# Rescheduling of the start-up work: value-tile splitting, value scale, LayerNorm statistics and the early load of the second x block

A Trainium2 kernel in raw Bass, reviewed for correctness before it was run.

## The reference

~~~python
import numpy as np
import jax
import jax.numpy as jnp
def _softmax(x, axis=-1):
    return jax.nn.softmax(x, axis=axis)
def _gelu(x):
    return jax.nn.gelu(x, approximate=True)
def _silu(x):
    return jax.nn.silu(x)
def _sigmoid(x):
    return jax.nn.sigmoid(x)
def _layernorm(x, axis=-1, eps=1e-05):
    m = jnp.mean(x, axis=axis, keepdims=True)
    v = jnp.var(x, axis=axis, keepdims=True)
    return (x - m) / jnp.sqrt(v + eps)
def _scatter_add(tgt, idx, src, axis=0):
    return tgt.at[idx].add(src)
def _segment_sum(src, seg, n):
    return jax.ops.segment_sum(src, seg, n)
kernel_name = 'mk_adj_preln_d1_adj_r2_b2a7dd'
def setup_inputs(seed: int=0):
    np.random.seed(seed)
    _w = jnp.asarray
    def _rec_inputs():
        import jax
        import jax.numpy as jnp
        _gk = jax.random.key(seed)
        x = 7.22e-05 + 1 * jax.random.normal(jax.random.fold_in(_gk, 1), (4096, 512), jnp.float32)
        _a = jax.random.bernoulli(jax.random.fold_in(_gk, 2), 0.00195312, (4096, 4096))
        _a = jnp.logical_or(_a, jnp.swapaxes(_a, -1, -2))
        _a = jnp.logical_or(_a, jnp.eye(4096, dtype=bool))
        _af = _a.astype(jnp.float32)
        adj = _af
        return (x, adj)
    x, adj = _rec_inputs()
    def _L0_gnn_setup():
        import jax, jax.numpy as jnp
        import numpy as np
        N = 4096
        D = 512
        key = jax.random.key(seed)
        ks = jax.random.split(key, 13)
        w_scale = 1.0 / np.sqrt(D)
        inp = {'query': jax.random.normal(ks[0], (N, D), dtype=jnp.float32), 'key': jax.random.normal(ks[1], (N, D), dtype=jnp.float32), 'value': jax.random.normal(ks[2], (N, D), dtype=jnp.float32), 'adj_matrix': jax.random.randint(ks[3], (N, N), 0, 2).astype(jnp.float32), 'Wq': jax.random.normal(ks[4], (D, D), dtype=jnp.float32) * w_scale, 'bq': jax.random.normal(ks[5], (D,), dtype=jnp.float32) * 0.01, 'Wk': jax.random.normal(ks[6], (D, D), dtype=jnp.float32) * w_scale, 'bk': jax.random.normal(ks[7], (D,), dtype=jnp.float32) * 0.01, 'Wv': jax.random.normal(ks[8], (D, D), dtype=jnp.float32) * w_scale, 'bv': jax.random.normal(ks[9], (D,), dtype=jnp.float32) * 0.01, 'Wm': jax.random.normal(ks[10], (D, D), dtype=jnp.float32) * w_scale, 'bm': jax.random.normal(ks[11], (D,), dtype=jnp.float32) * 0.01}
        return inp
    _L0_gnn_all = _L0_gnn_setup()
    _L0_gnn_in = {k: v for k, v in _L0_gnn_all.items() if k in ('key', 'value', 'Wq', 'bq', 'Wk', 'bk', 'Wv', 'bv', 'Wm', 'bm')}
    del _L0_gnn_all
    return {'x': x, 'adj': adj, 'L0_gnn_key': _L0_gnn_in['key'], 'L0_gnn_value': _L0_gnn_in['value'], 'L0_gnn_Wq': _L0_gnn_in['Wq'], 'L0_gnn_bq': _L0_gnn_in['bq'], 'L0_gnn_Wk': _L0_gnn_in['Wk'], 'L0_gnn_bk': _L0_gnn_in['bk'], 'L0_gnn_Wv': _L0_gnn_in['Wv'], 'L0_gnn_bv': _L0_gnn_in['bv'], 'L0_gnn_Wm': _L0_gnn_in['Wm'], 'L0_gnn_bm': _L0_gnn_in['bm']}
def reference(x, adj, L0_gnn_key, L0_gnn_value, L0_gnn_Wq, L0_gnn_bq, L0_gnn_Wk, L0_gnn_bk, L0_gnn_Wv, L0_gnn_bv, L0_gnn_Wm, L0_gnn_bm):
    import jax
    import jax.numpy as jnp
    def _L0_gnn_ref(query, key, value, adj_matrix, Wq, bq, Wk, bk, Wv, bv, Wm, bm):
        import jax, jax.numpy as jnp
        import numpy as np
        N = 4096
        D = 512
        q = query @ Wq.T + bq
        k = key @ Wk.T + bk
        v = value @ Wv.T + bv
        scale = q.shape[0] ** 0.5
        scores = jnp.einsum('nd,md->nm', q, k) / scale
        adj_scores = scores * adj_matrix
        adj_scores = jnp.where(jnp.abs(adj_scores) < 1e-05, -1000000000.0, adj_scores)
        prob = jax.nn.softmax(adj_scores, axis=-1)
        x = jnp.einsum('nm,md->nd', prob, v)
        return x @ Wm.T + bm
    h = jnp.maximum(_layernorm(x, axis=-1), 0.0)
    x = x + _L0_gnn_ref(h, L0_gnn_key, L0_gnn_value, adj, L0_gnn_Wq, L0_gnn_bq, L0_gnn_Wk, L0_gnn_bk, L0_gnn_Wv, L0_gnn_bv, L0_gnn_Wm, L0_gnn_bm)
    return x
_drawn_inputs = setup_inputs
def setup_inputs(seed=0):
    import zlib
    import numpy as np
    out = dict(_drawn_inputs(seed))
    spreads = {}
    factors = {'L0_gnn_bq': 64.0, 'L0_gnn_bk': 64.0, 'L0_gnn_bv': 6.089, 'L0_gnn_bm': 5.69}
    for name, (base, spread) in spreads.items():
        noise = np.random.default_rng([zlib.crc32(name.encode()), seed]).standard_normal(out[name].shape)
        drawn = base * np.exp(spread * noise) if base else spread * noise
        out[name] = jnp.asarray(drawn.astype(out[name].dtype))
    for name, factor in factors.items():
        out[name] = (out[name] * factor).astype(out[name].dtype)
    return out
~~~

## The kernel before

This version passed the check below.

Parts that the change does not touch are left out, as marked.

~~~python
import concourse.bass as bass
from concourse import mybir
from contextlib import ExitStack
def adjacency_attention(nc, x, adj, key, value, Wq, bq, Wk, bk, Wv, bv, Wm, bm, out):
    fp32 = mybir.dt.float32
    fp16 = mybir.dt.float16
    bf16 = mybir.dt.bfloat16
    i32 = mybir.dt.int32
    ALU = mybir.AluOpType
    ACT = mybir.ActivationFunctionType
    X = mybir.AxisListType.X
    ABSMAX = bass.bass_isa.ReduceOp.absmax
    P = 128
    N, D = x.shape
    M = key.shape[0]
    ND = D // P
    CW = 512
    CM = CW // P
    NC = M // CW
    NB = N // P
    STEPS = NB * NC
    PASS = 2 * NC
    NPASS = STEPS // PASS
    LAG_T = 9
    LAG_V = 10
    NPAIR = NC // 2
    ADJ_SLOTS = 4
    EPS = 1e-5
    ROOT = float(N) ** 0.5
    TOP = 8192.0
    PSCALE = 16384.0
    EXPONENT = 0x7F800000
    assert ROOT == 64.0 and NC == 8 and N % (2 * P) == 0 and M % CW == 0 and D == 4 * P
    ctx = ExitStack()
    with ctx:
        def sb(name, shape, dt=fp32):
            return ctx.enter_context(nc.sbuf_tensor(name, shape, dt))
        def sem(name):
            return ctx.enter_context(nc.semaphore(name))
# ... lines 40 to 44 left out
        B_sb = sb("B_sb", [P, 2, ND, D], fp16)
        xq = sb("xq", [P, D])
        ho = sb("ho", [P, 2, ND, P], fp16)
        osb = sb("osb", [P, D])
# ... lines 49 to 62 left out
        wmax = sb("wmax", [P, 2, 4])
        ast, bst, wst = sb("ast", [P, 7]), sb("bst", [P, 7]), sb("wst", [P, 7])
        kst, vst = sb("kst", [P, 7]), sb("vst", [P, 7])
        ounit = sb("ounit", [P, 1])
        bn = sb("bn", [P, 6])
        mv = sb("mv", [P, 2])
        rstd = sb("rstd", [P, 3])
        mhalf, half = sb("mhalf", [P, 1]), sb("half", [P, 1])
        hscale = sb("hscale", [P, 1])
        eps = sb("eps", [P, 1])
        qst = sb("qst", [P, 6])
        rs = sb("rs", [P, 2, 4])
        unit = sb("unit", [P, 2])
        cmx = sb("cmx", [P, 2, NC])
        smx = sb("smx", [P, 2, 3])
        psums = sb("psums", [P, 2, NPAIR])
        rsum = sb("rsum", [P, 2])
        def bank(name):
            return ctx.enter_context(nc.psum_tensor(name, [P, 512], fp32))
        S = [bank("S0"), bank("S1")]
        T = [bank("T0"), bank("T1")]
        O = [bank("O0"), bank("O1")]
        M0, M1 = bank("M0"), bank("M1")
        z0, z1 = Zbuf[:, 0, :], Zbuf[:, 1, :]
        def weight(z, at):
            return z[:, at:at + ND * D].rearrange("p (k d) -> p k d", k=ND)
        Wq_sb, Wk_sb = weight(z0, 0), weight(z0, ND * D)
        Wv_sb = weight(z1, 0)
        Wm_sb = weight(B_sb[:, :, :, :].rearrange("p a k d -> p (a k d)").bitcast(fp32), 0)
        WmT = weight(z0, ND * D)
        bqrep = pT[:, :, :, :, :].rearrange("p a b m n -> p (a b m n)").bitcast(fp32)[:, 0:ND * P]\
            .rearrange("p (k n) -> p k n", k=ND)
        bvrep = osb[:, :].rearrange("p (k n) -> p k n", k=ND)
        START = [T[0], T[1], O[0], O[1]]
        FILLS = ["A"] * ND + ["Wm^T"] * ND + ["B"] * (ND - 1) + [0] * ND + ["B"] + [1] * ND + ["bias"]
        FIRST_KEYS = 2
        for g in range(FIRST_KEYS, NC):
            FILLS += [g] * ND
        ASIDE = {2 * ND + ND - 1 + ND: S[0], FILLS.index("bias"): S[1]}
        def bank_of(n):
            return ASIDE[n] if n in ASIDE else START[sum(k not in ASIDE for k in range(n)) % len(START)]
        def last_in_bank(n):
            return max((k for k in range(n) if bank_of(k) is bank_of(n)), default=None)
        def read_by_act(n):
            return FILLS[n] == "Wm^T"
        def reads(n, by_act):
            return sum(read_by_act(k) == by_act for k in range(n + 1))
        def last_fill(what):
            return max(n for n, f in enumerate(FILLS) if f == what)
        ACT_SQUARES = [4, 5, 6, 6]
        V_SQUARES = [1, 2, 3, 4, 5, 6, 8, 10]
        V_TILES = [0] * 8 + [4 * n for n in range(9)]
        V_FIRST = V_TILES.count(0) - 1
        HS = 512.0
        def k_stage(g):
            at = Kbuf[:, (g + 1) * 2048:(g + 2) * 2048] if g < NC - 1 else z1[:, 2048:4096]
            return at.rearrange("p (j d) -> p j d", j=CM)
        def k_pair(g, half, s):
            at = (g * 2 + half) * ND * CW + s * CW
            return Kbuf[:, :].bitcast(fp16)[:, at:at + CW]
        V_PARTS = [(g * CM, CM) for g in range(NC - 1)] + [(M // P - 4, 2), (M // P - 2, 1), (M // P - 1, 1)]
        def v_stage(j, n=1):
            if j >= M // P - 2:
                return (xr, osb)[j - (M // P - 2)][:, :]
            return Vbuf[:, (j + 2) * D:(j + 2 + n) * D]
        def v_pair(j, half):
            at = (2 * j + half) * D
            return Vbuf[:, :].bitcast(fp16)[:, at:at + D]
        def blk(ap, s):
            return ap[:, s * P:(s + 1) * P]
        w_in = [sem(f"w_in{k}") for k in range(ND)]
        m_in, wv_in, bm_in = sem("m_in"), sem("wv_in"), sem("bm_in")
        b_in = sem("b_in")
        k_in = [sem(f"k_in{g}") for g in range(NC)]
        v_in = [sem(f"v_in{g}") for g in range(len(V_PARTS))]
        x_in = sem("x_in")
        x2_in = sem("x2_in")
        adj_in = [sem(f"adj_in{s}") for s in range(ADJ_SLOTS)]
        stored = sem("stored")
        ident_ready = sem("ident_ready")
        reps_ready = sem("reps_ready")
        start_mm = sem("start_mm")
        start_act = sem("start_act")
        start_dve = sem("start_dve")
        start_hi = sem("start_hi")
        aside_mm = sem("aside_mm")
        aside_read = sem("aside_read")
        wmax_ready = sem("wmax_ready")
        wmax_all = sem("wmax_all")
        a_small, b_small, w_small = sem("a_small"), sem("b_small"), sem("w_small")
        w_all = sem("w_all")
        w_hi = sem("w_hi")
        w_ready = sem("w_ready")
        ones_ready = sem("ones_ready")
        k_sum = sem("k_sum")
        k_sum2 = sem("k_sum2")
        k_root = sem("k_root")
        k_small = sem("k_small")
        k_all = sem("k_all")
        v_small = sem("v_small")
        v_sum = sem("v_sum")
        v_all = sem("v_all")
        v_root = sem("v_root")
        ounit_ready = sem("ounit_ready")
        v_hi = sem("v_hi")
        v_ready = sem("v_ready")
        bn_ready = sem("bn_ready")
        stats_ready = sem("stats_ready")
        var_ready = sem("var_ready")
# ... lines 172 to 180 left out
        q_scaled = sem("q_scaled")
        qTp_done = sem("qTp_done")
        q_hi = sem("q_hi")
        q_ready = sem("q_ready")
# ... lines 185 to 203 left out
        Q_SMALL = 10
        def wait(eng, s, v):
            if not (isinstance(v, int) and v <= 0):
                eng.wait_ge(s, v)
        class Step:
            def __init__(self, i, j):
                self.t, self.j, self.c, self.p = PASS * i + j, j, j % NC, (j // NC) % 2
                self.b = 2 * i + j // NC
                fixed = isinstance(i, int)
                t, b = (self.t, self.b) if fixed else (PASS + j, 2 + j // NC)
                late = fixed and i > 0
                self.has_scores = not late or t < STEPS
                self.has_max = t >= 1 and (not late or t - 1 < STEPS)
                self.has_T = t >= LAG_T and (not late or t - LAG_T < STEPS)
                self.has_V = t >= LAG_V and (not late or t - LAG_V < STEPS)
                self.has_prep = not late or b + 1 < NB
                self.has_exp = b >= 1 and (not late or b - 1 < NB)
                self.has_out = b >= 2 and (not late or b - 2 < NB)
                self.more_adj = not late or t + ADJ_SLOTS < STEPS
                self.more_x = not late or b + 2 < NB
                self.pair = NPAIR * 2 * i + (j - LAG_T) // 2
                self.adj_n = (PASS // ADJ_SLOTS) * i + j // ADJ_SLOTS
        LAST = LAG_V + 5
        FIRST = 2
        def run(engine, step):
            for i in range(FIRST):
                for j in range(PASS):
                    step(Step(i, j))
            with engine.Fori(FIRST, NPASS - 1) as i:
                for j in range(PASS):
                    step(Step(i, j))
            for j in range(PASS):
                step(Step(NPASS - 1, j))
            for j in range(LAST):
                step(Step(NPASS, j))
        block = ctx.enter_context(nc.Block())
        @block.sync
        def _(sp):
            def load_adj(b, c, slot):
                sp.dma_start(adjb[:, slot, :], adj[bass.ds(b * P, P), c * CW:(c + 1) * CW])\
                    .then_inc(adj_in[slot], 16)
            kv = key.rearrange("(g j p) d -> g p j d", p=P, j=CM)
            vv = value.rearrange("(j p) d -> p j d", p=P)
            wqv, wkv = [w.rearrange("(p k) d -> p k d", k=ND) for w in (Wq, Wk)]
            for k in range(ND):
                sp.dma_start(Wq_sb[:, k, :], wqv[:, k, :]).then_inc(w_in[k], 16)
                sp.dma_start(Wk_sb[:, k, :], wkv[:, k, :]).then_inc(w_in[k], 16)
            sp.dma_start(xq[:, :], x[0:P, :]).then_inc(x_in, 16)
            sp.dma_start(Wm_sb, Wm.rearrange("(k p) d -> p k d", p=P)).then_inc(m_in, 16)
            sp.dma_start(Wv_sb, Wv.rearrange("(p k) d -> p k d", k=ND)).then_inc(wv_in, 16)
            for g in range(NC):
                sp.dma_start(k_stage(g), kv[g, :, :, :]).then_inc(k_in[g], 16)
            for t in range(ADJ_SLOTS):
                load_adj(0, t, t)
            for g, (j, m) in enumerate(V_PARTS):
                if g == len(V_PARTS) - 1:
                    sp.wait_ge(start_mm, last_fill("bias") + 1)
                sp.dma_start(v_stage(j, m).rearrange("p (j d) -> p j d", j=m), vv[:, j:j + m, :])\
                    .then_inc(v_in[g], 16)
            sp.wait_ge(qTp_done, 1)
            sp.dma_start(xq[:, :], x[P:2 * P, :]).then_inc(x_in, 16)
            def step(s):
                if s.has_scores and s.more_adj:
                    wait(sp, z1_ready, s.t + 1)
                    load_adj(s.b + (s.c + ADJ_SLOTS) // NC, (s.c + ADJ_SLOTS) % NC, s.j % ADJ_SLOTS)
                if s.c == 0 and s.has_out:
                    o = s.b - 2
                    wait(sp, stored, 16 * o)
                    sp.dma_start(xr[:, :], x[bass.ds(o * P, P), :]).then_inc(x2_in, 16)
                if s.c == 6 and s.more_x:
                    wait(sp, qTp_done, s.b + 2)
                    sp.dma_start(xq[:, :], x[bass.ds((s.b + 2) * P, P), :]).then_inc(x_in, 16)
                if s.c == 7 and s.has_out:
                    o = s.b - 2
                    wait(sp, res_ready, o + 1)
                    sp.dma_start(out[bass.ds(o * P, P), :], xr[:, :]).then_inc(stored, 16)
            run(sp, step)
            sp.wait_ge(res_ready, NB)
            sp.dma_start(out[(NB - 1) * P:NB * P, :], xr[:, :]).then_inc(stored, 16)
            sp.wait_ge(stored, 16 * NB)
        @block.gpsimd
        def _(pool):
            pool.memset(mhalf[:, :], -0.5)
            pool.memset(half[:, :], 0.5)
            pool.memset(hscale[:, :], HS)
            pool.memset(eps[:, :], EPS)
            pool.memset(ident[:, :], 0.0).then_inc(ident_ready, 1)
            pool.wait_ge(ident_ready, 1)
            pool.affine_select(out=ident[:, :], in_=ident[:, :], compare_op=ALU.not_equal, fill=1.0,
                               base=0, pattern=[[-1, P]], channel_multiplier=1).then_inc(ident_ready, 1)
            def rstd_of(n):
                wait(pool, stats_ready, n)
                nc.gpsimd.tensor_tensor(rstd[:, 0:1], mv[:, 1:2], eps[:, :], ALU.add).then_inc(var_ready, 1)
                wait(pool, var_ready, n)
                nc.gpsimd.tensor_tensor(rstd[:, 1:2], rstd[:, 0:1], mhalf[:, :], ALU.pow).then_inc(root_ready, 1)
                wait(pool, root_ready, n)
                nc.gpsimd.tensor_tensor(rstd[:, 2:3], rstd[:, 1:2], hscale[:, :], ALU.mult).then_inc(rstd_ready, 1)
            rstd_of(1)
            def over_rows(dst, src, ready, done):
                wait(pool, *ready)
                nc.gpsimd.partition_all_reduce(dst, src, P, ABSMAX).then_inc(done, 1)
            over_rows(wmax[:, 1, 0:2], wmax[:, 0, 0:2], (wmax_ready, 1), wmax_all)
            over_rows(wst[:, 1:2], wst[:, 0:1], (w_small, 1), w_all)
            over_rows(wmax[:, 1, 2:4], wmax[:, 0, 2:4], (wmax_ready, 2), wmax_all)
            over_rows(kst[:, 2:3], kst[:, 0:1], (k_small, 1), k_root)
            pool.wait_ge(k_root, 1)
            nc.gpsimd.tensor_tensor(kst[:, 1:2], kst[:, 2:3], half[:, :], ALU.pow).then_inc(k_all, 1)
            def step(s):
                if s.c == 0 and s.has_prep:
                    rstd_of(s.b + 2)
                if isinstance(s.t, int) and s.t == V_FIRST - 1:
                    over_rows(vst[:, 2:3], vst[:, 0:1], (v_small, 1), v_root)
                    pool.wait_ge(v_root, 1)
                    nc.gpsimd.tensor_tensor(vst[:, 1:2], vst[:, 2:3], half[:, :], ALU.pow).then_inc(v_all, 1)
                if s.c == 2 and s.has_out:
                    wait(pool, x2_in, 16 * (s.b - 1))
# ... lines 320 to 322 left out
        def _(pe):
# ... lines 324 to 327 left out
            def transpose_x(n):
                wait(pe, xn_ready, n)
                wait(pe, q_ready, n - 1)
                for s in range(ND):
                    last = nc.tensor.transpose(blk(M0, s), blk(xq, s), ident[:, :])
                last.then_inc(xT_done, 1)
            def project_q(n, out_before):
# ... lines 335 to 344 left out
            def transpose_q(n):
                wait(pe, q_scaled, n)
                for s in range(ND):
                    last = nc.tensor.transpose(blk(M0, s), blk(xq, s), ident[:, :])
                last.then_inc(qTp_done, 1)
            fill = 0
            def bank_of_next():
# ... lines 352 to 417 left out
            def step(s):
                if s.has_scores:
                    if s.c == 0:
                        wait(pe, q_ready, s.b + 1)
                    if isinstance(s.t, int) and s.t < NC:
                        n = last_fill(s.t)
                        if s.t < len(ASIDE):
# ... lines 425 to 430 left out
                    last.then_inc(scores_done, 1)
                if isinstance(s.t, int) and s.t < NC - FIRST_KEYS:
                    transpose_key(s.t + FIRST_KEYS)
                if s.has_T:
# ... lines 435 to 442 left out
                if s.has_V:
                    jw = s.j - LAG_V
                    wait(pe, p_lo, s.t - LAG_V + 1)
                    if jw % NC == 0:
                        wait(pe, osb_ready, s.b - 2)
                    if isinstance(s.t, int) and s.t < LAG_V + NC:
                        wait(pe, v_ready, (s.t - LAG_V + 1) * CM)
                    for m in range(CM):
# ... lines 451 to 454 left out
                    last.then_inc(pv_done, 1)
                if s.c == 2 and s.has_prep:
                    transpose_x(s.b + 2)
                if s.c == 3 and s.has_prep:
                    project_q(s.b + 2, s.b - 2)
                if s.c == 4 and s.has_out:
                    o = s.b - 2
                    wait(pe, osb_ready, o + 1)
                    if s.has_prep:
                        wait(pe, q_small, Q_SMALL * (s.b + 1) + 1)
                    wait(pe, res_ready, o)
                    for f in range(ND):
                        last = nc.tensor.transpose(blk(M1, f), blk(osb, f), ident[:, :])
                    last.then_inc(oTp_done, 1)
                if s.c == 5 and s.has_prep:
                    transpose_q(s.b + 2)
                if s.c == 6 and s.has_out:
# ... lines 472 to 478 left out
        def _(act):
# ... lines 480 to 487 left out
            def q_high(n, p):
                wait(act, qTp_done, n)
                nc.scalar.activation(qT[:, p, 0, :, :].rearrange("p s n -> p (s n)"), M0[:, :], ACT.Copy).then_inc(q_hi, 1)
            fill = 0
# ... lines 492 to 522 left out
            for s in range(ND - 1):
                high_of(B_sb[:, 0, s, :], bst[:, 4:5])
                if s == 1:
                    q_high(1, 0)
# ... lines 527 to 529 left out
            key_high(0)
            high_of(B_sb[:, 0, ND - 1, :], bst[:, 4:5])
            key_high(1)
            fill += 1
# ... lines 534 to 542 left out
            def value_high(j):
                if j == 0:
                    act.wait_ge(v_small, 5)
                if j >= 2:
                    act.wait_ge(v_ready, j - 1)
                nc.scalar.activation(v_pair(j, 0), v_stage(j), ACT.Copy, scale=vst[:, 4:5]).then_inc(v_hi, 1)
            for g in range(V_SQUARES[0]):
                square_value(g)
            def step(s):
                if s.has_T:
# ... lines 553 to 555 left out
                    nc.scalar.activation(pT[:, ju % 2, 0, :, :].rearrange("p m n -> p (m n)"), T[ju % 2][:, :],
                                         ACT.Copy, scale=PSCALE).then_inc(p_hi, 1)
                if isinstance(s.t, int) and s.t < NC - FIRST_KEYS:
                    key_high(s.t + FIRST_KEYS)
                if s.has_scores:
# ... lines 561 to 563 left out
                if s.c % 2 == 0 and s.has_exp:
# ... lines 565 to 568 left out
                    nc.scalar.activation(at, at, ACT.Exp, bias=smx[:, pp, 1:2], scale=smx[:, pp, 2:3],
                                         accum_out=psums[:, pp, k:k + 1]).then_inc(exp_done, 1)
                if isinstance(s.t, int) and s.t < len(V_TILES) - 1:
                    for j in range(V_TILES[s.t], V_TILES[s.t + 1]):
                        value_high(j)
                if s.c == 2 and s.has_prep:
                    h_T(s.b + 2, s.b - 2)
                if s.c == 4 and s.has_out:
                    wait(act, oTp_done, s.b - 1)
                    if s.has_prep:
                        wait(act, qp_done, s.b + 2)
                    nc.scalar.activation(ho[:, 0, :, :].rearrange("p s n -> p (s n)"), M1[:, :], ACT.Copy).then_inc(oT_hi, 1)
                if s.c == 5 and s.has_prep:
                    q_high(s.b + 2, 1 - s.p)
                if isinstance(s.t, int) and s.t < len(V_SQUARES) - 1:
                    for g in range(V_SQUARES[s.t], V_SQUARES[s.t + 1]):
                        square_value(g)
            run(act, step)
        @block.vector
        def _(dve):
            def row_stats(n):
                wait(dve, x_in, 16 * n)
                nc.vector.bn_stats(bn[:, :], xq[:, :]).then_inc(bn_ready, 1)
            def mean_var():
                nc.vector.bn_aggr(mv[:, :], bn[:, :]).then_inc(stats_ready, 1)
            def normalise(n):
                wait(dve, rstd_ready, n)
                nc.vector.tensor_scalar(xq[:, :], xq[:, :], mv[:, 0:1], rstd[:, 2:3], ALU.subtract, ALU.mult)\
                    .then_inc(xn_ready, 1)
            def row_scales(n):
                first = Q_SMALL * (n - 1)
                wait(dve, qp_done, n)
                nc.vector.scalar_tensor_tensor(out=xq[:, :], in0=M1[:, :], scalar=ast[:, 5:6], in1=qbias[:, :],
                                               op0=ALU.mult, op1=ALU.add).then_inc(q_small, 1)
                wait(dve, q_small, first + 1)
                nc.vector.tensor_reduce(qst[:, 0:1], xq[:, :], X, ALU.max, apply_absolute_value=True).then_inc(q_small, 1)
                nc.vector.tensor_reduce(qst[:, 4:5], M0[:, 0:2], X, ALU.add).then_inc(q_small, 1)
                wait(dve, q_small, first + 2)
                nc.vector.tensor_scalar_max(qst[:, 1:2], qst[:, 0:1], 2.0 ** -20).then_inc(q_small, 1)
                wait(dve, q_small, first + 3)
                nc.vector.tensor_scalar(qst[:, 5:6], qst[:, 4:5], wst[:, 5:6], wcol[:, ND:ND + 1],
                                        ALU.mult, ALU.add).then_inc(q_small, 1)
                wait(dve, q_small, first + 4)
                nc.vector.tensor_scalar(qst[:, 2:3].bitcast(i32), qst[:, 1:2].bitcast(i32), EXPONENT, None,
# ... lines 613 to 615 left out
                wait(dve, q_small, first + 7)
                nc.vector.tensor_scalar(xq[:, :], xq[:, :], qst[:, 3:4], TOP, ALU.mult, ALU.mult).then_inc(q_scaled, 1)
            def row_units(n, p):
                first = Q_SMALL * (n - 1)
                wait(dve, q_small, first + 7)
                nc.vector.tensor_scalar(unit[:, p:p + 1], qst[:, 2:3], kunit, None, ALU.mult).then_inc(q_small, 1)
                nc.vector.tensor_scalar(rs[:, p, 0:1], qst[:, 3:4], kper, None, ALU.mult).then_inc(q_small, 1)
                wait(dve, q_small, first + 9)
                nc.vector.tensor_scalar(rs[:, p, 3:4], qst[:, 5:6], rs[:, p, 0:1], None, ALU.mult)
                nc.vector.tensor_scalar(rs[:, p, 1:2], rs[:, p, 0:1], 1e-5, None, ALU.mult)
                nc.vector.tensor_scalar(rs[:, p, 2:3], rs[:, p, 0:1], -1e9, None, ALU.mult).then_inc(q_small, 1)
            def h_low(n):
                wait(dve, h_hi, n)
# ... lines 629 to 639 left out
            kscale, kunit, kper = kst[:, 4:5], kst[:, 5:6], kst[:, 6:7]
            vscale = vst[:, 4:5]
            dve.wait_ge(b_in, 48)
            dve.wait_ge(ident_ready, 2)
            for k in range(ND):
                nc.vector.tensor_scalar(bqrep[:, k, :], ident[:, :], 0.0, bqc[:, k:k + 1], ALU.mult, ALU.add)
                last = nc.vector.tensor_scalar(bvrep[:, k, :], ident[:, :], 0.0, bvc[:, k:k + 1], ALU.mult, ALU.add)
            last.then_inc(reps_ready, 1)
            row_stats(1)
            dve.wait_ge(bn_ready, 1)
            mean_var()
            normalise(1)
            def scale_of(st, chain, least, top, unit_of):
                nc.vector.tensor_scalar_max(st[:, 0:1], st[:, 1:2], least).then_inc(chain, 1)
                dve.wait_ge(chain, 2)
# ... lines 655 to 657 left out
                nc.vector.reciprocal(st[:, 3:4], st[:, 2:3]).then_inc(chain, 1)
                nc.vector.tensor_scalar(st[:, 5:6], st[:, 2:3], unit_of, None, ALU.mult)
                dve.wait_ge(chain, 4)
                nc.vector.tensor_scalar(st[:, 4:5], st[:, 3:4], top, None, ALU.mult)
                nc.vector.tensor_scalar(st[:, 6:7], st[:, 3:4], 1.0 / unit_of, None, ALU.mult).then_inc(chain, 1)
            fill = 0
            def low_of(high, low, scale):
                nonlocal fill
                dve.wait_ge(start_hi, sum(f not in ("Wm^T", "bias") for f in FILLS[:fill + 1]))
                nc.vector.scalar_tensor_tensor(out=low, in0=bank_of(fill)[:, :], scalar=scale, in1=high,
                                               op0=ALU.mult, op1=ALU.subtract).then_inc(start_dve, 1)
                fill += 1
            def largest(at, weights):
# ... lines 671 to 674 left out
            def scale_of_product(st, chain, at, n, unit_of):
                dve.wait_ge(wmax_all, n)
                nc.vector.tensor_tensor(st[:, 1:2], wmax[:, 1, at:at + 1], wmax[:, 1, at + 1:at + 2], ALU.mult)\
                    .then_inc(chain, 1)
                dve.wait_ge(chain, 1)
                scale_of(st, chain, 2.0 ** -40, 2 * TOP / D, unit_of)
            for k in range(ND):
                dve.wait_ge(w_in[k], 32)
            largest(0, (Wq_sb, Wk_sb))
            scale_of_product(ast, a_small, 0, 1, D / (2 * TOP) / HS)
            for s in range(ND):
                low_of(A_sb[:, 0, s, :], A_sb[:, 1, s, :], ast[:, 4:5])
            dve.wait_ge(aside_read, 2)
            nc.vector.tensor_reduce(wst[:, 0:1], wcol[:, 0:ND], X, ALU.max, apply_absolute_value=True).then_inc(w_small, 1)
            dve.wait_ge(w_all, 1)
            scale_of(wst, w_small, 2.0 ** -40, TOP, 1.0 / (TOP * HS))
            dve.wait_ge(w_small, 5)
            nc.vector.tensor_scalar(wpair[:, :, 0], wcol[:, 0:ND], wst[:, 4:5], None, ALU.mult).then_inc(w_hi, 1)
            dve.wait_ge(w_hi, 1)
            nc.vector.scalar_tensor_tensor(out=wpair[:, :, 1], in0=wcol[:, 0:ND], scalar=wst[:, 4:5], in1=wpair[:, :, 0],
                                           op0=ALU.mult, op1=ALU.subtract).then_inc(w_ready, 1)
            h_low(1)
            dve.wait_ge(m_in, 16)
            dve.wait_ge(wv_in, 16)
            largest(2, (Wm_sb, Wv_sb))
            scale_of_product(bst, b_small, 2, 2, D / (2 * TOP))
            fill += ND
            def square_key(g):
                dve.wait_ge(k_in[g], 16)
                dve.wait_ge(aside_mm, 2)
                if k2 := g - ACT_SQUARES[-1]:
                    dve.wait_ge(k_sum2, k2)
                rows = k_stage(g).rearrange("p j d -> p (j d)")
                scrap = pT[:, :, :, :, :].rearrange("p a b m n -> p (a b m n)").bitcast(bf16)[:, 0:CM * D]
                nc.vector.tensor_tensor_reduce(out=scrap, in0=rows, in1=rows, scale=1.0, scalar=0.0, op0=ALU.mult,
                                               op1=ALU.add, accum_out=ksum[:, g:g + 1]).then_inc(k_sum2, 1)
            def key_low(g):
                for s in range(ND):
                    low_of(k_pair(g, 0, s), k_pair(g, 1, s), kscale)
            row_scales(1)
            def low_b(s):
                low_of(B_sb[:, 0, s, :], B_sb[:, 1, s, :], bst[:, 4:5])
            for s in range(NC - ACT_SQUARES[-1]):
                square_key(ACT_SQUARES[-1] + s)
                low_b(s)
            q_low(1, 0)
            dve.wait_ge(k_sum, ACT_SQUARES[-1])
            dve.wait_ge(k_sum2, NC - ACT_SQUARES[-1])
            nc.vector.tensor_reduce(kst[:, 0:1], ksum[:, :], X, ALU.max).then_inc(k_small, 1)
            dve.wait_ge(k_all, 1)
            scale_of(kst, k_small, 2.0 ** -40, TOP, 1.0 / (TOP * TOP * ROOT))
            dve.wait_ge(k_small, 5)
            low_b(2)
            key_low(0)
            row_units(1, 0)
            low_b(3)
            key_low(1)
            dve.wait_ge(bm_in, 16)
            dve.wait_ge(start_mm, fill + 1)
            nc.vector.tensor_tensor(obias[:, :], bank_of(fill)[:, :], obias[:, :], ALU.add).then_inc(start_dve, 1)
            fill += 1
            def value_low(j):
                dve.wait_ge(v_hi, j + 1)
                nc.vector.scalar_tensor_tensor(out=v_pair(j, 1), in0=v_stage(j), scalar=vscale,
                                               in1=v_pair(j, 0), op0=ALU.mult, op1=ALU.subtract).then_inc(v_ready, 1)
            def step(s):
                r = s.p
                z = Zbuf[:, r, s.c * CW:(s.c + 1) * CW]
                if s.c == 0 and s.has_prep:
                    row_stats(s.b + 2)
                if s.has_scores:
                    if s.c == 0:
                        wait(dve, q_small, Q_SMALL * (s.b + 1))
                        if s.has_prep:
                            wait(dve, bn_ready, s.b + 2)
                    wait(dve, scores_done, s.t + 1)
                    wait(dve, adj_in[s.j % ADJ_SLOTS], 16 * (s.adj_n + 1))
                    wait(dve, pT_done, s.t - PASS + 1)
                    wait(dve, drop_ready, s.t)
                    nc.vector.scalar_tensor_tensor(out=z, in0=S[s.j % 2][:, :], scalar=rs[:, r, 3:4],
                                                   in1=adjb[:, s.j % ADJ_SLOTS, :], op0=ALU.add, op1=ALU.mult)\
                        .then_inc(z1_ready, 1)
                if s.c == 0 and s.has_prep:
                    mean_var()
                if s.has_max:
                    if not s.has_scores:
                        wait(dve, drop_ready, s.t)
                    q, c = (s.j - 1) // NC % 2, (s.j - 1) % NC
                    last = Zbuf[:, q, c * CW:(c + 1) * CW]
                    nc.vector.tensor_tensor_reduce(out=last, in0=drop[:, :], in1=last, scale=1.0, scalar=-3.4e38,
                                                   op0=ALU.add, op1=ALU.max, accum_out=cmx[:, q, c:c + 1])\
                        .then_inc(cmax_ready, 1)
                    if s.c == 0:
                        wait(dve, cmax_ready, s.t)
                        nc.vector.tensor_reduce(smx[:, q, 0:1], cmx[:, q, :], X, ALU.max).then_inc(rowmax_ready, 1)
                        wait(dve, exp_done, NPAIR * (s.b - 2))
                        nc.vector.tensor_copy(smx[:, q, 2:3], unit[:, q:q + 1]).then_inc(smax_ready, 1)
                        wait(dve, rowmax_ready, s.b)
                        nc.vector.tensor_scalar(smx[:, q, 1:2], smx[:, q, 0:1], unit[:, q:q + 1], -1.0,
                                                ALU.mult, ALU.mult).then_inc(smax_ready, 1)
                if s.has_T:
                    ju = s.j - LAG_T
                    wait(dve, p_hi, s.t - LAG_T + 1)
                    nc.vector.scalar_tensor_tensor(out=pT[:, ju % 2, 1, :, :].rearrange("p m n -> p (m n)"),
                                                   in0=T[ju % 2][:, :], scalar=PSCALE,
                                                   in1=pT[:, ju % 2, 0, :, :].rearrange("p m n -> p (m n)"),
                                                   op0=ALU.mult, op1=ALU.subtract).then_inc(p_lo, 1)
                if isinstance(s.t, int) and s.t < NC - FIRST_KEYS:
                    key_low(s.t + FIRST_KEYS)
                if s.has_scores:
                    wait(dve, abs_ready, s.t + 1)
                    nc.vector.tensor_scalar(drop[:, :], drop[:, :], rs[:, r, 1:2], rs[:, r, 2:3], ALU.is_lt, ALU.mult)\
                        .then_inc(drop_ready, 1)
                if isinstance(s.t, int) and s.t < len(V_TILES) - 1:
                    for j in range(V_TILES[s.t], V_TILES[s.t + 1]):
                        value_low(j)
                if isinstance(s.t, int):
                    if s.t == V_FIRST - 1:
                        dve.wait_ge(v_sum, len(V_PARTS))
                        nc.vector.tensor_reduce(vst[:, 0:1], vsum[:, :], X, ALU.max).then_inc(v_small, 1)
                        dve.wait_ge(v_all, 1)
                        scale_of(vst, v_small, 2.0 ** -40, 2 * TOP, 1.0 / (2 * TOP))
                        dve.wait_ge(v_small, 5)
                        nc.vector.tensor_tensor(ounit[:, :], vst[:, 5:6], bst[:, 5:6], ALU.mult).then_inc(ounit_ready, 1)
                if s.c == 1 and s.has_prep:
                    normalise(s.b + 2)
                if s.c == 1 and s.has_out:
                    o, q = s.b - 2, s.p
                    wait(dve, exp_done, NPAIR * (o + 1))
                    nc.vector.tensor_reduce(rsum[:, 0:1], psums[:, q, :], X, ALU.add).then_inc(rsum_ready, 1)
                    wait(dve, rsum_ready, 2 * o + 1)
                    nc.vector.reciprocal(rsum[:, 1:2], rsum[:, 0:1]).then_inc(rsum_ready, 1)
                    wait(dve, rsum_ready, 2 * o + 2)
                    wait(dve, pv_done, NC * (o + 1))
                    wait(dve, oTp_done, o)
                    nc.vector.tensor_scalar(osb[:, :], O[q][:, :], rsum[:, 1:2], 1.0 / PSCALE, ALU.mult, ALU.mult)\
                        .then_inc(osb_ready, 1)
                if s.c == 2 and s.has_prep:
                    h_low(s.b + 2)
                if s.c == 3 and s.has_prep:
                    row_scales(s.b + 2)
                    row_units(s.b + 2, 1 - s.p)
                if s.c == 4 and s.has_out:
                    oT_low(s.b - 1)
                if s.c == 5 and s.has_prep:
                    q_low(s.b + 2, 1 - s.p)
                if s.c == 6 and s.has_out:
                    wait(dve, outp_done, s.b - 1)
                    wait(dve, xr_ready, s.b - 1)
                    if isinstance(s.t, int):
                        dve.wait_ge(ounit_ready, 1)
                    nc.vector.scalar_tensor_tensor(out=xr[:, :], in0=M1[:, :], scalar=ounit[:, :], in1=xr[:, :],
                                                   op0=ALU.mult, op1=ALU.add).then_inc(res_ready, 1)
            run(dve, step)
_INS = ["x", "adj", "L0_gnn_key", "L0_gnn_value", "L0_gnn_Wq", "L0_gnn_bq", "L0_gnn_Wk", "L0_gnn_bk",
        "L0_gnn_Wv", "L0_gnn_bv", "L0_gnn_Wm", "L0_gnn_bm"]
_OUTS = [((4096, 512), "float32")]
def kernel(**inputs):
    import numpy as _np
    import concourse.bacc as _bacc
    from concourse import mybir as _mybir
    from concourse.bass_utils import run_bass_kernel_spmd as _run
    nc = _bacc.Bacc("TRN2", target_bir_lowering=False, num_devices=1)
    arrays, args = {}, []
    for name in _INS:
        a = _np.ascontiguousarray(inputs[name])
        arrays[f"in_{name}_dram"] = a
        args.append(nc.dram_tensor(f"in_{name}_dram", a.shape, _mybir.dt.from_np(a.dtype), kind="ExternalInput").ap())
    for i, (shape, dtype) in enumerate(_OUTS):
        dt = _mybir.dt.from_np(_np.dtype(dtype))
        args.append(nc.dram_tensor(f"out_{i}_dram", shape, dt, kind="ExternalOutput").ap())
# ... lines 846 to 849 left out
~~~

## The change

The change takes stalls out of the Vector engine's path. `row_stats` and `mean_var` move to later places in the first step of each block, so score work goes first. The value scale is finished one step after its row maximum is handed to Pool, so the cross-partition reduce overlaps useful work. The 32 value tiles are split over seven steps instead of eight. On the sync queue, the second x block is loaded ahead of the later value parts, so its statistics are not held up by the value traffic.

~~~diff
--- before.py
+++ after.py
@@ -110,9 +110,9 @@
         def last_fill(what):
             return max(n for n, f in enumerate(FILLS) if f == what)
         ACT_SQUARES = [4, 5, 6, 6]
         V_SQUARES = [1, 2, 3, 4, 5, 6, 8, 10]
-        V_TILES = [0] * 8 + [4 * n for n in range(9)]
+        V_TILES = [0] * 8 + [0, 4, 9, 14, 18, 23, 28, 32]
         V_FIRST = V_TILES.count(0) - 1
         HS = 512.0
         def k_stage(g):
             at = Kbuf[:, (g + 1) * 2048:(g + 2) * 2048] if g < NC - 1 else z1[:, 2048:4096]
@@ -255,14 +255,15 @@
                 sp.dma_start(k_stage(g), kv[g, :, :, :]).then_inc(k_in[g], 16)
             for t in range(ADJ_SLOTS):
                 load_adj(0, t, t)
             for g, (j, m) in enumerate(V_PARTS):
+                if g == 4:
+                    sp.wait_ge(qTp_done, 1)
+                    sp.dma_start(xq[:, :], x[P:2 * P, :]).then_inc(x_in, 16)
                 if g == len(V_PARTS) - 1:
                     sp.wait_ge(start_mm, last_fill("bias") + 1)
                 sp.dma_start(v_stage(j, m).rearrange("p (j d) -> p j d", j=m), vv[:, j:j + m, :])\
                     .then_inc(v_in[g], 16)
-            sp.wait_ge(qTp_done, 1)
-            sp.dma_start(xq[:, :], x[P:2 * P, :]).then_inc(x_in, 16)
             def step(s):
                 if s.has_scores and s.more_adj:
                     wait(sp, z1_ready, s.t + 1)
                     load_adj(s.b + (s.c + ADJ_SLOTS) // NC, (s.c + ADJ_SLOTS) % NC, s.j % ADJ_SLOTS)
@@ -739,24 +740,18 @@
                                                in1=v_pair(j, 0), op0=ALU.mult, op1=ALU.subtract).then_inc(v_ready, 1)
             def step(s):
                 r = s.p
                 z = Zbuf[:, r, s.c * CW:(s.c + 1) * CW]
-                if s.c == 0 and s.has_prep:
-                    row_stats(s.b + 2)
                 if s.has_scores:
                     if s.c == 0:
                         wait(dve, q_small, Q_SMALL * (s.b + 1))
-                        if s.has_prep:
-                            wait(dve, bn_ready, s.b + 2)
                     wait(dve, scores_done, s.t + 1)
                     wait(dve, adj_in[s.j % ADJ_SLOTS], 16 * (s.adj_n + 1))
                     wait(dve, pT_done, s.t - PASS + 1)
                     wait(dve, drop_ready, s.t)
                     nc.vector.scalar_tensor_tensor(out=z, in0=S[s.j % 2][:, :], scalar=rs[:, r, 3:4],
                                                    in1=adjb[:, s.j % ADJ_SLOTS, :], op0=ALU.add, op1=ALU.mult)\
                         .then_inc(z1_ready, 1)
-                if s.c == 0 and s.has_prep:
-                    mean_var()
                 if s.has_max:
                     if not s.has_scores:
                         wait(dve, drop_ready, s.t)
                     q, c = (s.j - 1) // NC % 2, (s.j - 1) % NC
@@ -771,8 +766,10 @@
                         nc.vector.tensor_copy(smx[:, q, 2:3], unit[:, q:q + 1]).then_inc(smax_ready, 1)
                         wait(dve, rowmax_ready, s.b)
                         nc.vector.tensor_scalar(smx[:, q, 1:2], smx[:, q, 0:1], unit[:, q:q + 1], -1.0,
                                                 ALU.mult, ALU.mult).then_inc(smax_ready, 1)
+                if s.c == 0 and s.has_prep:
+                    row_stats(s.b + 2)
                 if s.has_T:
                     ju = s.j - LAG_T
                     wait(dve, p_hi, s.t - LAG_T + 1)
                     nc.vector.scalar_tensor_tensor(out=pT[:, ju % 2, 1, :, :].rearrange("p m n -> p (m n)"),
@@ -782,21 +779,26 @@
                 if isinstance(s.t, int) and s.t < NC - FIRST_KEYS:
                     key_low(s.t + FIRST_KEYS)
                 if s.has_scores:
                     wait(dve, abs_ready, s.t + 1)
+                    if s.c == 0 and s.has_prep:
+                        wait(dve, bn_ready, s.b + 2)
                     nc.vector.tensor_scalar(drop[:, :], drop[:, :], rs[:, r, 1:2], rs[:, r, 2:3], ALU.is_lt, ALU.mult)\
                         .then_inc(drop_ready, 1)
+                if isinstance(s.t, int) and s.t == V_FIRST:
+                    dve.wait_ge(v_all, 1)
+                    scale_of(vst, v_small, 2.0 ** -40, 2 * TOP, 1.0 / (2 * TOP))
+                    dve.wait_ge(v_small, 5)
+                    nc.vector.tensor_tensor(ounit[:, :], vst[:, 5:6], bst[:, 5:6], ALU.mult).then_inc(ounit_ready, 1)
                 if isinstance(s.t, int) and s.t < len(V_TILES) - 1:
                     for j in range(V_TILES[s.t], V_TILES[s.t + 1]):
                         value_low(j)
                 if isinstance(s.t, int):
                     if s.t == V_FIRST - 1:
                         dve.wait_ge(v_sum, len(V_PARTS))
                         nc.vector.tensor_reduce(vst[:, 0:1], vsum[:, :], X, ALU.max).then_inc(v_small, 1)
-                        dve.wait_ge(v_all, 1)
-                        scale_of(vst, v_small, 2.0 ** -40, 2 * TOP, 1.0 / (2 * TOP))
-                        dve.wait_ge(v_small, 5)
-                        nc.vector.tensor_tensor(ounit[:, :], vst[:, 5:6], bst[:, 5:6], ALU.mult).then_inc(ounit_ready, 1)
+                if s.c == 0 and s.has_prep:
+                    mean_var()
                 if s.c == 1 and s.has_prep:
                     normalise(s.b + 2)
                 if s.c == 1 and s.has_out:
                     o, q = s.b - 2, s.p
~~~

## The check

The check is the build for the chip, then a run in the instruction-level simulator with its race detector on. The run must end, and the outputs must be finite and agree with the reference within bounds. The ways it can end:

A. it passes
B. a data race: two accesses to the same memory (SBUF, PSUM or DRAM) that nothing orders, a PSUM bank conflict among them
C. a semaphore race: a wait that different increments can meet, or an increment or clear that is not ordered with a wait and can change what the wait sees
D. deadlock or hang: instructions wait on each other for ever, whether the build finds the cycle, the simulator stops, or the run times out
E. NaN or inf turns up in an output or on the way
F. wrong values: finite, but they differ from the reference by more than the check allows
G. a read of memory that was never written or still holds another tile's data, or an access out of bounds
H. the build refuses the kernel: no space, an operand or instruction that the hardware rules do not allow, or a check of the builder such as low-precision accumulation
I. the chip stops the program with an error

## The review, before the run

**Sync queue (deadlock risk).** SP now stops at `g == 4` on `sp.wait_ge(qTp_done, 1)`, so value parts 4–9 wait for the first q transpose.
- That transpose needs x block 0, the weights, `row_scales(1)` and Pool's early reductions. All those loads are issued earlier.
- ACT squares only part 0 before its steps (`V_SQUARES[0]` is 1). Its first need of part 4 is at t=3, while `q_high(1, 0)` comes before `key_high(0)` in program order. There is no cycle.
- Part 9 still waits for the bias fill before overwriting `osb` (`bvrep`).

**`xq` and `x_in`.** The reload keeps its guard, `qTp_done >= 1`. That follows the statistics, the normalise, both transposes and `row_scales`. The first 16 counts of `x_in` were consumed on that chain, so two loads never share the semaphore in flight.

**Value tile counts.** `V_TILES` still holds nine zeros, so `V_FIRST` is 8. Boundaries 0, 4, 9, 14, 18, 23, 28, 32 cover steps 8–14 and all 32 tiles once.
- PE asks `v_ready` for 4, 8, …, 32 at t=10…17. DVE has 4, 9, 14, 18, 23, 28, 32 after steps 8…14, always ahead.
- `v_pair(j)` lies over `v_stage(j-2)`. `act.wait_ge(v_ready, j - 1)` still orders that reuse, and ACT and DVE walk equal ranges per step, so groups of five interleave.
- Tiles 30 and 31 sit in `xr` and `osb`, and are now consumed at t=14. SP refills `xr` at t=16 after `z1_ready >= 17`, and DVE writes `osb` at t=17. Both gaps grew.

**Value scale (the place that deserves the least trust).** DVE posts `v_small` 1 at the end of t=7. Pool, also at t=7, reduces, takes the root and posts `v_all`. Only then does Pool enter `rstd_of(3)` at t=8.
- DVE at t=8 waits `v_all`, and posts `mean_var` for that `rstd_of` at the step's end. Pool has posted `v_all` before it blocks, so neither waits on the other.
- The scale block stands ahead of the `value_low` loop, so `vscale` is ready. ACT's `act.wait_ge(v_small, 5)` follows its abs and exp of t=8, and DVE needs abs 9 before reaching the scale. There is no cycle.
- `v_small` still totals 5: one reduce plus four in `scale_of`. `vst[:, 0:1]` is rewritten only after Pool has read it, by `v_all`.
- `ounit` is first read at t=22, behind `ounit_ready`.

**LayerNorm statistics.** `row_stats(b+2)` runs after the maxima, the `bn_ready` wait sits before the drop op, and `mean_var` comes last.
- The wait is nested in `if s.has_scores`. `has_prep` at c=0 last holds at b=30 (t=240 < 256), so the wait is never skipped when `mean_var` runs.
- `bn` and `mv` are single buffers. The previous `normalise` waited on `rstd_ready`, which follows Pool's read of `mv` and the previous `bn_aggr`. Pool's rewrite of `rstd` follows the new `stats_ready`, posted after that `normalise`.
- `normalise(b+2)` is at c=1, after `mean_var` on the same engine. Pool needs nothing else from DVE between them.
- `x_in` for b+2 is issued at c=6 of the previous block behind `qTp_done`, fed by c=3 and c=5 work. Waiting for it after the maxima cannot close a loop.

**Waits that left the start of c=0.** The first `scalar_tensor_tensor` used to sit behind `x_in` and `bn_ready`. It touches neither `xq` nor `bn`. Its own waits on `q_small`, `scores_done`, `adj_in`, `pT_done` and `drop_ready` cover its operands, including `Zbuf` space that held `Wq_sb` at t=0, since `scores_done` follows PE's weight reads.

**Other.** No PSUM access moves between banks or engines beyond its semaphores. Shapes, dtypes and arithmetic are unchanged, and every moved instruction keeps its operands. The hidden lines are outside the diff, and no visible dependence on the old order remains open.

Chances: A 93%, B 2%, C 1%, D 2%, E 0.5%, F 0.5%, G 0.5%, H 0.3%, I 0.2%.

Forecast: A.

## The result

The version passed the check.

## Which parts matter

Each of these was run through the same check:

- the change without its part at lines 259 to 264 (from `if g == len(V_PARTS) - 1:`) of the kernel before: passed the check
- the change without its part at lines 748 to 758 (from `if s.has_prep:`) of the kernel before: deadlocked ("DeadlockException: Deadlock detected! / simulate(): machine quiescent with 50 timeline(s) still parked — deadlock: /   core 0 I-3413: parked on SemWait { wait: SyncWait { sync_type: semaphore, id: 179, ant_name: Some("z1_ready"), wait_mode: sem_ge_imm, wait_value: Some(1), wait_reg: None }, receive_overhead_ns: 8 }")
- the change without its part at lines 786 to 798 (from `nc.vector.tensor_scalar(drop[:, :], drop[:, :], rs[:, r, 1:2], rs[:, r`) of the kernel before: deadlocked ("DeadlockException: Deadlock detected! / simulate(): machine quiescent with 18 timeline(s) still parked — deadlock: /   core 0 I-3440: parked on SemWait { wait: SyncWait { sync_type: semaphore, id: 179, ant_name: Some("z1_ready"), wait_mode: sem_ge_imm, wait_value: Some(3), wait_reg: None }, receive_overhead_ns: 4 }")

## Why

The version passes. The runs with a part left out show how tightly its moved statistics lines depend on each other.

**`row_stats` before the `bn_ready` wait.** At t=0, b is 0, so the wait asks for `bn_ready` 2. Only `row_stats(1)` has run before the steps, so the count is 1. In the new order `row_stats(2)` follows the maxima. `wait(dve, bn_ready, s.b + 2)` comes after it, in front of the drop op, and `mean_var()` comes last.

The run without the part at lines 748 to 758 keeps the old wait in front of the first `scalar_tensor_tensor`, while `row_stats` has already moved behind it. It also keeps the old `mean_var()` call, which stands behind that wait and is never reached. In Vector's code order the waiter now stands first and the increment that would release it stands later in the same queue. Vector waits for itself at t=0 and never posts `z1_ready`. The tool's parked wait on `z1_ready` with value 1 agrees. This is what SP's `wait(sp, z1_ready, s.t + 1)` asks at t=0, though the message names no engine.

**`mean_var` kept once per block.** The run without the part at lines 786 to 798 lacks the new `mean_var()` after the value-maximum block, while the old call is also gone. Pool's `rstd_of(2)`, at its t=0, waits for `stats_ready` 2, which nothing posts. Vector finishes t=0, posts `z1_ready` a second time at t=1, then stops in `normalise(2)` on `rstd_ready` 2. The parked wait on `z1_ready` with value 3 fits this count. That run also lacked the new `bn_ready` wait and the new scale block, but it stopped before it could say anything of either.

With all parts present, `bn_ready` and `stats_ready` each rise once before the steps and once for b=0 to 30, which is 32 for 32 blocks. The `bn_ready` wait before the drop op orders the write of `bn` before `bn_aggr` reads it. Dropping that wait alone would leave a read after write on one engine with no visible semaphore wait between the two (not run).

**Value scale.** Vector posts `v_small` 1 at the end of t=7. Pool's reduce and root also stand at its t=7, ahead of `rstd_of(3)` at t=8. Vector waits for `v_all` at t=8 and posts the third `stats_ready` only afterwards. Pool therefore gives before it waits. Had the Pool work stood behind `rstd_of(3)`, Pool would wait for a `stats_ready` that Vector posts only after `v_all`, and both would stop (not run). `scale_of` stands in front of the `value_low` loop, and ACT's first `value_high` waits for `v_small` 5.

**Value tiles.** `V_FIRST` stays 8. Vector has 4, 9, 14, 18, 23, 28 and 32 tiles after steps 8 to 14, while PE needs 4 to 32 over t=10 to 17. `v_pair(j)` covers `v_stage(j-2)`, and `act.wait_ge(v_ready, j - 1)` orders that reuse whatever the group size. A group order that differed between ACT and Vector could stop them (not run).

**SP queue.** Keeping the old SP order passed, so the early `xq` load is not needed for correctness. In the new order, what must reach `qTp_done` 1 depends on loads issued before `g == 4`. The same `qTp_done` wait guards `xq` in both places.

**Not settled.** No run leaves out the tile split or the scale move by itself, and no timing is shown. Parts of PE, ACT, Pool and Vector are left out of the print, so those arguments rest on the visible waits.

## On a chip

The pass says nothing of speed: Pool's value reduce can now overlap Vector's next step. The SBUF page of the Trainium skill says a Vector instruction with two SBUF inputs and a GpSimd instruction that reads SBUF lock each other out, so some of the overlap may be lost to blocking. The overlap itself is read from the code, and no chip run is shown.

## The review in hindsight

The forecast was right. The step that decided it was the statistics paragraph: "`row_stats(b+2)` runs after the maxima, the `bn_ready` wait sits before the drop op, and `mean_var` comes last." Both deadlocked runs break exactly that order. In one the wait comes ahead of its own increment, and in the other `mean_var` is missing. The review also checked that the wait nested in `if s.has_scores` is never skipped when `mean_var` runs.

The clearing of the SP move agrees with both the full pass and the run that kept the old SP order.

The review gave least trust to the value scale. Its argument there, that Pool posts `v_all` before it blocks in `rstd_of(3)`, holds in the visible code and the whole version passed, but no left-out run tests it. A small gap is that the review never said what the old `bn_ready` position would do once `row_stats` had moved: Vector would wait on itself at t=0.

## What to carry to other kernels

When work is moved later in one engine's queue, check that every wait in that queue which needs its increment stands behind it, and still ahead of the instruction the wait protects. A wait left ahead of its own increment stops the engine, as the run that kept the old `bn_ready` wait showed. Count producer calls per block after a move, because a call removed in one place and not put back can starve another engine, and the stall may be reported on an unrelated semaphore. To read such a deadlock, turn the parked wait's value into a step number, then look for the last thing the silent engine did.
